# Bias rows rebuilt as three bfloat16 parts for the PE, and the last layer-norm pass on the Vector engine interleaved chunk by chunk

A Trainium2 kernel in raw Bass, reviewed for correctness before it was run.

## The reference

~~~python
import numpy as np
import jax
import jax.numpy as jnp
def _softmax(x, axis=-1):
    return jax.nn.softmax(x, axis=axis)
def _gelu(x):
    return jax.nn.gelu(x, approximate=True)
def _silu(x):
    return jax.nn.silu(x)
def _sigmoid(x):
    return jax.nn.sigmoid(x)
def _layernorm(x, axis=-1, eps=1e-05):
    m = jnp.mean(x, axis=axis, keepdims=True)
    v = jnp.var(x, axis=axis, keepdims=True)
    return (x - m) / jnp.sqrt(v + eps)
def _scatter_add(tgt, idx, src, axis=0):
    return tgt.at[idx].add(src)
def _segment_sum(src, seg, n):
    return jax.ops.segment_sum(src, seg, n)
kernel_name = 'mk_gnn_resnorm_d2_gnn_r32_5ad5a2'
def setup_inputs(seed: int=0):
    np.random.seed(seed)
    _w = jnp.asarray
    def _rec_inputs():
        import jax
        import jax.numpy as jnp
        _gk = jax.random.key(seed)
        x = -0.0008691 + 1 * jax.random.normal(jax.random.fold_in(_gk, 1), (50000, 128), jnp.float32)
        src = jax.random.randint(jax.random.fold_in(_gk, 2), (50000,), 0, 50000, jnp.int32)
        dst = jnp.minimum((50000 * jax.random.uniform(jax.random.fold_in(_gk, 3), (50000,)) ** 2.0).astype(jnp.int32), 49999)
        _o = jnp.argsort(dst, stable=True)
        src = src[_o]
        dst = dst[_o]
        edge_attr_128 = 0.000167468 + 1.0002 * jax.random.normal(jax.random.fold_in(_gk, 11), (50000, 128), jnp.float32)
        return (x, src, dst, edge_attr_128)
    x, src, dst, edge_attr_128 = _rec_inputs()
    def _L0_gnn_setup():
        import jax, jax.numpy as jnp
        import numpy as np
        N_NODES = 10000
        N_EDGES = 20000
        IN_DIM = 128
        OUT_DIM = 128
        key = jax.random.key(seed)
        k1, k2, k3 = jax.random.split(key, 3)
        x = jax.random.normal(k1, (N_NODES, IN_DIM), dtype=jnp.float32)
        edge_index = jax.random.randint(k2, (2, N_EDGES), 0, N_NODES, dtype=jnp.int64)
        W = jax.random.normal(k3, (IN_DIM, OUT_DIM), dtype=jnp.float32) * (1.0 / np.sqrt(IN_DIM))
        b = jnp.zeros((OUT_DIM,), dtype=jnp.float32)
        return {'x': x, 'edge_index': edge_index, 'W': W, 'b': b}
    _L0_gnn_all = _L0_gnn_setup()
    _L0_gnn_in = {k: v for k, v in _L0_gnn_all.items() if k in ('W', 'b')}
    del _L0_gnn_all
    def _L1_gnn_setup():
        import jax, jax.numpy as jnp
        import numpy as np
        N_NODES = 625
        N_EDGES = 10000
        D = 128
        LN_EPS = 1e-05
        key = jax.random.key(seed)
        k1, k2, k3, k4 = jax.random.split(key, 4)
        x = jax.random.normal(k1, (N_NODES, D), dtype=jnp.float32)
        edge_index = jax.random.randint(k2, (2, N_EDGES), 0, N_NODES, dtype=jnp.int64)
        edge_attr = jax.random.normal(k3, (N_EDGES, D), dtype=jnp.float32)
        W = jax.random.normal(k4, (3 * D, D), dtype=jnp.float32) / np.sqrt(3 * D)
        b = jnp.zeros((D,), dtype=jnp.float32)
        gamma = jnp.ones((D,), dtype=jnp.float32)
        beta = jnp.zeros((D,), dtype=jnp.float32)
        return {'x': x, 'edge_index': edge_index, 'edge_attr': edge_attr, 'W': W, 'b': b, 'gamma': gamma, 'beta': beta}
    _L1_gnn_all = _L1_gnn_setup()
    _L1_gnn_in = {k: v for k, v in _L1_gnn_all.items() if k in ('W', 'b', 'gamma', 'beta')}
    del _L1_gnn_all
    return {'x': x, 'src': src, 'dst': dst, 'edge_attr_128': edge_attr_128, 'L0_gnn_W': _L0_gnn_in['W'], 'L0_gnn_b': _L0_gnn_in['b'], 'L1_gnn_W': _L1_gnn_in['W'], 'L1_gnn_b': _L1_gnn_in['b'], 'L1_gnn_gamma': _L1_gnn_in['gamma'], 'L1_gnn_beta': _L1_gnn_in['beta']}
def reference(x, src, dst, edge_attr_128, L0_gnn_W, L0_gnn_b, L1_gnn_W, L1_gnn_b, L1_gnn_gamma, L1_gnn_beta):
    import jax
    import jax.numpy as jnp
    def _L0_gnn_ref(x, edge_index, W, b):
        import jax, jax.numpy as jnp
        import numpy as np
        N_NODES = 10000
        N_EDGES = 20000
        IN_DIM = 128
        OUT_DIM = 128
        n = x.shape[0]
        loop = jnp.arange(n, dtype=edge_index.dtype)
        src = jnp.concatenate([edge_index[0], loop])
        dst = jnp.concatenate([edge_index[1], loop])
        xw = x @ W
        ones = jnp.ones(dst.shape, dtype=x.dtype)
        deg = jax.ops.segment_sum(ones, dst, num_segments=n)
        dinv = jnp.where(deg > 0, jax.lax.rsqrt(deg), 0.0)
        norm = dinv[src] * dinv[dst]
        msg = xw[src] * norm[:, None]
        out = jax.ops.segment_sum(msg, dst, num_segments=n) + b
        return jax.nn.relu(out)
    def _L1_gnn_ref(x, edge_index, edge_attr, W, b, gamma, beta):
        import jax, jax.numpy as jnp
        import numpy as np
        N_NODES = 625
        N_EDGES = 10000
        D = 128
        LN_EPS = 1e-05
        row, col = (edge_index[0], edge_index[1])
        msg_in = jnp.concatenate([x[row], x[col], edge_attr], axis=-1)
        h = msg_in @ W + b
        mu = jnp.mean(h, axis=-1, keepdims=True)
        var = jnp.mean(jnp.square(h - mu), axis=-1, keepdims=True)
        h = (h - mu) * jax.lax.rsqrt(var + LN_EPS) * gamma + beta
        msg = jax.nn.relu(h)
        out = jax.ops.segment_sum(msg, row, num_segments=x.shape[0])
        return out
    edge_index = jnp.stack([src, dst])
    x = _layernorm(x + _L0_gnn_ref(x, edge_index, L0_gnn_W, L0_gnn_b), axis=-1)
    x = _layernorm(x + _L1_gnn_ref(x, edge_index, edge_attr_128, L1_gnn_W, L1_gnn_b, L1_gnn_gamma, L1_gnn_beta), axis=-1)
    return x
_drawn_inputs = setup_inputs
def setup_inputs(seed=0):
    import zlib
    import numpy as np
    out = dict(_drawn_inputs(seed))
    spreads = {'L0_gnn_b': (0.0, 0.1),
     'L1_gnn_b': (0.0, 0.1),
     'L1_gnn_gamma': (1.0, 0.2),
     'L1_gnn_beta': (0.0, 0.1)}
    factors = {}
    for name, (base, spread) in spreads.items():
        noise = np.random.default_rng([zlib.crc32(name.encode()), seed]).standard_normal(out[name].shape)
        drawn = base * np.exp(spread * noise) if base else spread * noise
        out[name] = jnp.asarray(drawn.astype(out[name].dtype))
    for name, factor in factors.items():
        out[name] = (out[name] * factor).astype(out[name].dtype)
    return out
~~~

## The kernel before

This version passed the check below.

Parts that the change does not touch are left out, as marked.

~~~python
from contextlib import ExitStack
import concourse.bass as bass
from concourse import mybir
F32 = mybir.dt.float32
F16 = mybir.dt.float16
I32 = mybir.dt.int32
ALU = mybir.AluOpType
ACT = mybir.ActivationFunctionType
P = 128
EPS = 1e-5
ROWS = 8
HALF = 4
SLOTS = 4
HOTS = 8
DEEP = 4
LOG_ROWS = 3
LOG_CHUNK = 10
def program(nc, x, src, dst, edge_attr, w0, b0, w1, b1, gamma, beta, out):
    n_nodes, D = x.shape
    n_edges = src.shape[0]
    chunk = P * ROWS
    chunks = -(-n_nodes // chunk)
    cols = chunks * ROWS
    tail_rows = n_nodes - (chunks - 1) * chunk
    tail_p = tail_rows // ROWS
    assert tail_p * ROWS == tail_rows and chunks % 2 == 1
    spare = -(-n_nodes // P) * P
    table_rows = spare + (1 + HALF) * P
# ... lines 29 to 32 left out
    def dram(name, rows=table_rows):
        return nc.dram_tensor(name, (rows, D), F32, kind="Internal").ap()
    x1_dram = dram("x1_dram", n_nodes)
    agg, osum = dram("agg"), dram("osum")
    with ExitStack() as ctx:
        def sb(name, shape, dt=F32):
            return ctx.enter_context(nc.sbuf_tensor(name, shape, dt))
        def psum(name, shape=(P, HALF, P)):
            return ctx.enter_context(nc.psum_tensor(name, list(shape), F32))
        def sem(name):
            return ctx.enter_context(nc.semaphore(name))
        def sems(name, n):
            return [sem(f"{name}{k}") for k in range(n)]
        ident = sb("ident", [P, P])
        earlier = sb("earlier", [P, HALF * P])
        zeros = sb("zeros", [P, ROWS * D])
        iota_i = sb("iota_i", [P, cols], I32)
        iota_h = sb("iota_h", [P, cols], F16)
        spare_i = sb("spare_i", [P, HALF], I32)
        spare_f = sb("spare_f", [P, HALF])
        own_i = sb("own_i", [P, 1], I32)
        own_f = sb("own_f", [P, 1])
        w0_sb = sb("w0_sb", [P, D])
        w1_sb = sb("w1_sb", [P, 3, D])
        b0_row = sb("b0_row", [1, HALF, D])
        b1_row = sb("b1_row", [1, HALF, D])
        ones_row = sb("ones_row", [1, P])
        gamma_sb = sb("gamma_sb", [P, D])
        beta_sb = sb("beta_sb", [P, D])
        eps_sb = sb("eps_sb", [P, 1])
        row_i = [sb("src_row_i", [P, HALF, P], I32), sb("dst_row_i", [P, HALF, P], I32)]
        row_f = [sb("src_row_f", [P, HALF, P]), sb("dst_row_f", [P, HALF, P])]
        key = [sb("src_key", [P, HALF * P]), sb("dst_key", [P, HALF * P])]
        safe = [sb("src_safe", [P, tiles], I32), sb("dst_safe", [P, tiles], I32)]
        key_i = sb("key_i", [P, tiles], I32)
        place_i = sb("place_i", [P, 3, tiles], I32)
        place = [sb("src_place", [P, 2, tiles]), sb("dst_place", [P, 2, tiles])]
        dinv = sb("dinv", [P, cols])
        root = sb("root", [P, cols])
        xin = [sb(f"xin{k}", [P, ROWS, D]) for k in range(SLOTS)]
        ain = [sb(f"ain{k}", [P, ROWS, D]) for k in range(SLOTS)]
        self_in = [sb(f"self_in{h}", [P, HALF, D]) for h in range(2)]
        dinv_s = [sb(f"dinv_s{h}", [P, HALF]) for h in range(2)]
        dout = [sb(f"dout{k}", [P, ROWS, D]) for k in range(SLOTS)]
        turned = [sb(f"turned{h}", [P, HALF, P]) for h in range(2)]
        stats = [sb(f"stats{h}", [P, ROWS, 6]) for h in range(2)]
        tmp = [sb(f"tmp{h}", [P, 4, ROWS]) for h in range(2)]
        mean = [sb(f"mean{h}", [P, ROWS]) for h in range(2)]
        spread = [sb(f"spread{h}", [P, ROWS]) for h in range(2)]
        dev = [sb(f"dev{h}", [P, ROWS]) for h in range(2)]
        rstd = [sb(f"rstd{h}", [P, ROWS]) for h in range(2)]
        hot_p = [sb(f"hot_p{k}", [P, P], F16) for k in range(HOTS)]
        hot_c = [sb(f"hot_c{k}", [P, cols], F16) for k in range(HOTS)]
# ... lines 86 to 91 left out
        to_spare = [sb(f"to_spare{g}", [P, HALF]) for g in range(2)]
        got_a = [[sb(f"got_a{g}_{k}", [P, D]) for k in range(HALF)] for g in range(DEEP)]
        got_b = [[sb(f"got_b{g}_{k}", [P, D]) for k in range(HALF)] for g in range(DEEP)]
        place_s = [sb(f"place_s{g}", [P, HALF]) for g in range(DEEP)]
        hot_t = [sb(f"hot_t{g}", [P, HALF, P]) for g in range(2)]
        junk = [sb(f"junk{k}", [P, cols]) for k in range(HALF)]
        weight = [sb(f"weight{g}", [P, HALF]) for g in range(2)]
        ea = [sb(f"ea{g}", [P, HALF, D]) for g in range(2)]
        in_t = [sb(f"in_t{w}", [P, HALF, P]) for w in range(3)]
        hid = [sb(f"hid{g}", [P, HALF, D]) for g in range(2)]
        hid2 = [sb(f"hid2{g}", [P, HALF, D]) for g in range(2)]
        msg = [sb(f"msg{g}", [P, HALF, D]) for g in range(2)]
        total = [sb(f"total{g}", [P, HALF, D]) for g in range(2)]
        bank = [psum(f"bank{k}") for k in range(8)]
        look = [bank[4 + k][:, :, :].rearrange("p a b -> p (a b)")[:, 0:cols] for k in range(HALF)]
        count_ps = bank[0][:, :, :].rearrange("p a b -> p (a b)")[:, 0:cols]
        s_iota, s_const, s_zero, s_weights = sem("s_iota"), sem("s_const"), sem("s_zero"), sem("s_weights")
        s_rows, s_rowf, s_turn_key = sem("s_rows"), sem("s_rowf"), sem("s_turn_key")
        s_dve, s_place = sem("s_dve"), sem("s_place")
        s_issued = sem("s_issued")
        s_hot, s_counted, s_root, s_dinv = sem("s_hot"), sem("s_counted"), sem("s_root"), sem("s_dinv")
        s_fill1, s_fill2 = sem("s_fill1"), sem("s_fill2")
        c_place, c_hot, c_look, c_pick, c_scaled = (
            sem(n) for n in ("c_place", "c_hot", "c_look", "c_pick", "c_scaled"))
        c_stage, c_got, c_turn, c_same, c_step, c_list, c_sum, c_total, c_put = (
            sem("c_stage"), sems("c_got", DEEP * HALF), sem("c_turn"), sem("c_same"), sem("c_step"), sem("c_list"),
            sem("c_sum"), sem("c_total"), sems("c_put", 2))
        d_sums, d_x, d_st = sems("d_sums", SLOTS), sems("d_xin", SLOTS), sems("d_st", SLOTS)
        d_stage, d_self, d_add, d_scaled, d_turn, d_turned, d_prod, d_pre, d_step, d_stat, d_dev, d_rstd, d_x1 = (
            sem(n) for n in ("d_stage", "d_self", "d_add", "d_scaled", "d_turn", "d_turned", "d_prod", "d_pre", "d_step",
                             "d_stat", "d_dev", "d_rstd", "d_x1"))
        e_ea, e_got, e_put = sems("e_ea", 2), sems("e_got", DEEP * HALF), sems("e_put", 2)
        e_stage, e_turn, e_same, e_step, e_list, e_sum, e_total = (
            sem(n) for n in ("e_stage", "e_turn", "e_same", "e_step", "e_list", "e_sum", "e_total"))
        e_in, e_ready, e_h, e_stat, e_mom, e_scaled, e_dev, e_rstd, e_norm, e_msg = (
            sem(n) for n in ("e_in", "e_ready", "e_h", "e_stat", "e_mom", "e_scaled", "e_dev", "e_rstd", "e_norm",
                             "e_msg"))
        f_sums, f_x, f_st = sems("f_sums", SLOTS), sems("f_xin", SLOTS), sems("f_st", SLOTS)
        f_add, f_step, f_stat, f_dev, f_rstd, f_out = (
            sem(n) for n in ("f_add", "f_step", "f_stat", "f_dev", "f_rstd", "f_out"))
        def over(eng, count, period, *parts):
            low, high = min(a for a, _ in parts), max(a for a, _ in parts)
            def step(n):
                for a, part in parts:
                    if 0 <= n + a < count:
                        part((n + a) % period, (n + a) // period)
# ... lines 138 to 151 left out
        def node_rows(table, c):
            if isinstance(c, int) and c == chunks - 1:
                return table[n_nodes - tail_rows:n_nodes, :].rearrange("(p r) d -> p r d", r=ROWS)
            return table[bass.ds(c * chunk, chunk), :].rearrange("(p r) d -> p r d", r=ROWS)
        def held(c):
            return tail_p if isinstance(c, int) and c == chunks - 1 else P
        def uses(k):
            return len(range(k, chunks, SLOTS))
        groups, units = 2 * rounds, 2 * chunks
        block = ctx.enter_context(nc.Block())
        @block.sync
        def _(sp):
            sp.wait_ge(s_iota, 2)
            for side, ids in enumerate((dst, src)):
                side = 1 - side
                for c in range(HALF):
                    t0, t1 = c * P, min((c + 1) * P, full_tiles)
                    sp.dma_start(row_i[side][0:t1 - t0, c, :],
                                 ids[t0 * P:t1 * P].rearrange("(t e) -> t e", e=P)).then_inc(s_rows, 16)
                at = full_tiles % P
                sp.dma_start(row_i[side][at:at + 1, HALF - 1, 0:tail_edges],
                             ids[full_tiles * P:n_edges].rearrange("(t e) -> t e", t=1)).then_inc(s_rows, 16)
            for to, of in ((w0_sb[:, :], w0), (w1_sb[:, :, :], w1.rearrange("(w p) d -> p w d", p=P)),
                           *((row[:, j, :], b.rearrange("(a d) -> a d", a=1))
                             for row, b in ((b0_row, b0), (b1_row, b1)) for j in range(HALF))):
                sp.dma_start(to, of).then_inc(s_weights, 16)
            for to, of in ((gamma_sb, gamma), (beta_sb, beta)):
                sp.dma_start(to[:, :], of.rearrange("(a d) -> a d", a=1).to_broadcast([P, D])).then_inc(s_weights, 16)
            def zero_chunk(table, i):
                return sp.dma_start(table[bass.ds(i * chunk, chunk), :].rearrange("(p r) d -> p r d", r=ROWS),
                                    zeros[:, :].rearrange("p (r d) -> p r d", d=D))
            def zero_spare(table):
                return sp.dma_start(table[chunks * chunk:table_rows, :],
                                    zeros[:, 0:(table_rows - chunks * chunk) // P * D])
            sp.wait_ge(s_zero, 1)
            with sp.Fori(0, chunks) as i:
                zero_chunk(agg, i).then_inc(s_fill1, 16)
            zero_spare(agg).then_inc(s_fill1, 16)
            zero_spare(osum).then_inc(s_fill2, 16)
            with sp.Fori(1, chunks + 1) as i:
                sp.wait_ge(c_sum, i * 2 - 1)
                zero_chunk(osum, i - 1).then_inc(s_fill2, 16)
            for s in c_put:
                sp.wait_ge(s, 16 * HALF * rounds)
            def load_d(k, i):
# ... lines 197 to 199 left out
                since(sp, d_x1, 2 * (c - SLOTS) + 2)
                sp.dma_start(xin[k][0:held(c), :, :], node_rows(x, c)).then_inc(d_x[k], 16)
            over(sp, chunks, SLOTS, (0, load_d))
            def load_e(g, r):
                n = r * 2 + g
# ... lines 205 to 219 left out
            def load_f(k, i):
# ... lines 221 to 223 left out
                since(sp, f_out, c - SLOTS + 1)
                sp.dma_start(xin[k][0:held(c), :, :], node_rows(x1_dram, c)).then_inc(f_x[k], 16)
            over(sp, chunks, SLOTS, (0, load_f))
            for k in range(SLOTS):
                sp.wait_ge(f_st[k], 16 * uses(k))
        @block.gpsimd
        def _(pool):
# ... lines 231 to 238 left out
            nc.gpsimd.memset(eps_sb[:, :], EPS).then_inc(s_const, 1)
            nc.gpsimd.memset(ones_row[:, :], 1.0).then_inc(s_const, 1)
            pool.wait_ge(s_const, 4)
            nc.gpsimd.affine_select(out=ident[:, :], in_=ident[:, :], compare_op=ALU.not_equal, fill=1.0, base=0,
# ... lines 243 to 247 left out
            def take(table, lists, staged, into, got, used, k):
                def part(g, r):
                    n = r * DEEP + g
                    if staged is not None and k == 0:
# ... lines 252 to 254 left out
                    nc.gpsimd.indirect_dma_start(
                        into[g][k][:, :], None, table, bass.IndirectOffsetOnAxis(lists[g][:, k:k + 1], 0),
                        bounds_check=n_nodes - 1, oob_is_err=True).then_inc(got[g * HALF + k], 16)
                return part
            def put(table, listed, copied, added, k):
                def part(g, r):
                    n, r, g = r * DEEP + g, r * (DEEP // 2) + g // 2, g % 2
                    if k == 0:
# ... lines 263 to 266 left out
                    nc.gpsimd.indirect_dma_start(
                        table, bass.IndirectOffsetOnAxis(give[g][:, k:k + 1], 0), total[g][:, k, :], None,
                        bounds_check=table_rows - 1, oob_is_err=True, compute_op=ALU.add).then_inc(added[g], 16)
                return part
            def first_put(g, r):
                if isinstance(r, int) and r == 0 and g == 0:
                    pool.wait_ge(s_fill1, 16 * (chunks + 1))
                put(agg, c_list, c_total, c_put, 0)(g, r)
            over(pool, groups, DEEP, (0, first_put), *((0, put(agg, c_list, c_total, c_put, k)) for k in range(1, HALF)),
                 *((3, take(x, take_a, c_stage, got_a, c_got, c_scaled, k)) for k in range(HALF)))
            def add_d(q, i):
# ... lines 278 to 281 left out
                nc.gpsimd.tensor_tensor(self_in[h][:, :, :], xin[k][:, part, :],
                                        dinv_s[h][:, :].unsqueeze(2).to_broadcast([P, HALF, D]),
                                        ALU.mult).then_inc(d_self, 1)
                if h == 0:
                    pool.wait_ge(d_sums[k], i * 16 + 16)
                pool.wait_ge(d_self, u + 1)
                nc.gpsimd.tensor_tensor(ain[k][:, part, :], ain[k][:, part, :], self_in[h][:, :, :],
                                        ALU.add).then_inc(d_add, 1)
            over(pool, units, 2 * SLOTS, (0, add_d))
            for k in range(SLOTS):
                pool.wait_ge(d_st[k], 16 * uses(k))
            pool.wait_ge(s_fill2, 16 * (chunks + 1))
            parts = []
            for k in range(HALF):
# ... lines 296 to 300 left out
            def add_f(k, i):
                pool.wait_ge(f_sums[k], i * 16 + 16)
                pool.wait_ge(f_x[k], i * 16 + 16)
                nc.gpsimd.tensor_tensor(xin[k][:, :, :], ain[k][:, :, :], xin[k][:, :, :], ALU.add).then_inc(f_add, 1)
            over(pool, chunks, SLOTS, (0, add_f))
        @block.tensor
        def _(pe):
# ... lines 308 to 320 left out
            def turn_keys(staged, compared, turn):
                def part(g, r):
                    n = r * DEEP + g
                    pe.wait_ge(staged, n + 1)
# ... lines 325 to 330 left out
            def sum_group(of, g, h, place_of):
                for t in range(HALF):
                    for j in range(t, HALF):
                        at = (j + 1) * P if j == t else t * P
                        last = nc.tensor.matmul(place_of[:, t, :], same[h][j][:, at:at + P], of[h][:, j, :],
                                                start=j == t, stop=j == HALF - 1)
                return last
            pe.wait_ge(s_root, 1)
            pe.wait_ge(s_dinv, 1)
            def turn_place(g, r):
# ... lines 341 to 343 left out
                for k in range(HALF):
                    last = nc.tensor.transpose(bank[2][:, k, :], place_s[g][:, k:k + 1].to_broadcast([P, P]),
                                               ident[:, :])
                last.then_inc(c_place, 1)
            def look_up(g, r):
                n = r * DEEP + g
                pe.wait_ge(c_hot, n + 1)
                since(pe, c_pick, n)
                for k in range(HALF):
                    last = nc.tensor.matmul(look[k], hot_t[g % 2][:, k, :], dinv[:, :], start=True, stop=True)
                last.then_inc(c_look, 1)
            def sum_c(g, r):
                n = r * DEEP + g
                pe.wait_ge(c_same, n + 1)
                pe.wait_ge(c_scaled, n + 1)
                since(pe, c_total, n)
                sum_group(hid, g, g % 2, bank[3]).then_inc(c_sum, 1)
            over(pe, groups, DEEP, (2, look_up), (3, turn_place), (0, sum_c), (3, turn_keys(c_stage, c_same, c_turn)))
            pe.wait_ge(s_weights, (4 + 2 * HALF) * 16)
            pe.wait_ge(c_same, groups)
            pe.wait_ge(c_total, groups)
            def turn_d(q, i):
                k, h, u = q // 2, q % 2, i * 2 * SLOTS + q
                pe.wait_ge(d_scaled, u + 1)
                since(pe, d_turned, u - 1)
                for j in range(HALF):
                    last = nc.tensor.transpose(bank[h][:, j, :], ain[k][:, h * HALF + j, :], ident[:, :])
                last.then_inc(d_turn, 1)
            def prod_d(q, i):
                h, u = q % 2, i * 2 * SLOTS + q
                pe.wait_ge(d_turned, u + 1)
                since(pe, d_pre, u - 1)
                for j in range(HALF):
                    nc.tensor.matmul(bank[2 + h][:, j, :], turned[h][:, j, :], w0_sb[:, :], start=j == 0, stop=False,
                                     skip_group_check=True)
                nc.tensor.matmul(bank[2 + h][:, :, :], ones_row[:, :], b0_row[:, :, :], start=False, stop=True,
                                 skip_group_check=True).then_inc(d_prod, 1)
            over(pe, units, 2 * SLOTS, (1, turn_d), (0, prod_d))
            pe.wait_ge(d_pre, units)
            def turn_in(g, r):
                n, v, h = r * DEEP + g, r * (DEEP // 2) + g // 2, g % 2
                since(pe, e_ready, n)
                for w, rows in enumerate((got_a, got_b)):
                    for k in range(HALF):
                        pe.wait_ge(e_got[g * HALF + k], r * 32 + 32)
                        nc.tensor.transpose(bank[4 + w][:, k, :], rows[g][k][:, :], ident[:, :])
                loads = 1
                if isinstance(n, int) and n >= groups - 2:
                    here = full_tiles - n * HALF
                    loads = (1 if here > 0 else 0) + (1 if 0 <= here < HALF and tail_edges else 0)
                pe.wait_ge(e_ea[h], v * 16 + loads * 16)
                for k in range(HALF):
                    last = nc.tensor.transpose(bank[6][:, k, :], ea[h][:, k, :], ident[:, :])
                last.then_inc(e_in, 1)
            def hidden(g, r):
                n = r * DEEP + g
                pe.wait_ge(e_ready, n + 1)
                since(pe, e_scaled, n)
                for k in range(HALF):
                    for w in range(3):
                        nc.tensor.matmul(bank[7][:, k, :], in_t[w][:, k, :], w1_sb[:, w, :],
                                         start=k == 0 and w == 0, stop=False, skip_group_check=True)
                last = nc.tensor.matmul(bank[7][:, :, :], ones_row[:, :], b1_row[:, :, :], start=False, stop=True,
                                        skip_group_check=True)
                last.then_inc(e_h, 1)
            def sum_e(g, r):
                n, g = r * DEEP + g, g % 2
                pe.wait_ge(e_msg, n + 1)
                since(pe, e_total, n - 1)
                sum_group(msg, g, g, bank[2 + g]).then_inc(e_sum, 1)
            over(pe, groups, DEEP, (1, hidden), (0, sum_e), (2, turn_keys(e_stage, e_same, e_turn)), (2, turn_in))
        @block.scalar
        def _(act):
            act.wait_ge(s_counted, tiles)
            nc.scalar.activation(root[:, :], count_ps, ACT.Sqrt, bias=1.0).then_inc(s_root, 1)
            def copy_sums(summed, added, copied, banks):
                def part(g, r):
                    g, r = g % 2, r * (DEEP // 2) + g // 2
                    act.wait_ge(summed, r * 2 + g + 1)
                    since(act, added[g], r * HALF * 16)
                    nc.scalar.copy(total[g][:, :, :], banks[g][:, :, :]).then_inc(copied, 1)
                return part
            def scale_c(g, r):
                n, h = r * DEEP + g, g % 2
# ... lines 428 to 442 left out
            def turned_d(q, i):
                h, u = q % 2, i * 2 * SLOTS + q
                act.wait_ge(d_turn, u + 1)
                since(act, d_prod, u - 1)
                nc.scalar.copy(turned[h][:, :, :], bank[h][:, :, :]).then_inc(d_turned, 1)
            def dev_d(q, i):
                h, u = q % 2, i * 2 * SLOTS + q
# ... lines 450 to 453 left out
            def store_d(q, i):
                k, h, c = q // 2, q % 2, i * SLOTS + q // 2
                if h == 1:
                    act.wait_ge(d_x1, i * 2 * SLOTS + q + 1)
                    act.dma_start(node_rows(x1_dram, c), dout[k][0:held(c), :, :]).then_inc(d_st[k], 16)
            over(act, units, 2 * SLOTS, (2, scale_d), (1, turned_d), (0, dev_d), (-2, store_d))
            def ready(g, r):
# ... lines 461 to 479 left out
            def dev_f(k, i):
                c = i * SLOTS + k
                act.wait_ge(f_stat, c + 1)
                since(act, f_rstd, c - 1)
                nc.scalar.activation(dev[k % 2][:, :], spread[k % 2][:, :], ACT.Sqrt, bias=eps_sb[:, :],
                                     scale=1.0 / D).then_inc(f_dev, 1)
            def store_f(k, i):
                c = i * SLOTS + k
                act.wait_ge(f_out, c + 1)
                act.dma_start(node_rows(out, c), dout[k][0:held(c), :, :]).then_inc(f_st[k], 16)
            over(act, chunks, SLOTS, (1, dev_f), (0, store_f))
        @block.vector
        def _(dve):
            made = [0]
            def link(ins):
                made[0] += 1
                ins.then_inc(s_dve, 1)
# ... lines 497 to 507 left out
            for side in range(2):
                dve.wait_ge(s_turn_key, side + 1)
                link(nc.vector.tensor_copy(key[side][:, 0:tiles],
                                           bank[1 + side][:, :, :].rearrange("p a b -> p (a b)")[:, 0:tiles]))
                link(nc.vector.tensor_scalar(safe[side][:, :], key[side][:, 0:tiles], float(n_nodes - 1), None,
                                             ALU.min))
            for side in range(2):
                link(nc.vector.tensor_copy(key_i[:, :], key[side][:, 0:tiles]))
                nc.vector.tensor_scalar(place_i[:, 0, :], key_i[:, :], LOG_ROWS, P - 1, ALU.arith_shift_right,
                                        ALU.bitwise_and)
                nc.vector.tensor_scalar(place_i[:, 1, :], key_i[:, :], LOG_CHUNK, None, ALU.arith_shift_right)
                link(nc.vector.tensor_scalar(place_i[:, 2, :], key_i[:, :], ROWS - 1, None, ALU.bitwise_and))
                nc.vector.tensor_copy(place[side][:, 0, :], place_i[:, 0, :])
                link(nc.vector.scalar_tensor_tensor(out=place[side][:, 1, :], in0=place_i[:, 1, :],
                                                    scalar=float(ROWS), in1=place_i[:, 2, :], op0=ALU.mult,
                                                    op1=ALU.add))
            def stage(key_side, lists, got, uses, compared, staged):
                def part(g, r):
                    n = r * DEEP + g
                    for k in range(HALF):
                        since(dve, got[g * HALF + k], r * uses * 16)
                    since(dve, compared, n - DEEP + 1)
                    for side, to in lists:
                        nc.vector.tensor_copy(to[g][:, :], safe[side][:, bass.ds(n * HALF, HALF)])
                    if key_side == 1:
                        nc.vector.tensor_copy(place_s[g][:, :], place[0][:, 0, bass.ds(n * HALF, HALF)])
                    nc.vector.tensor_copy(key_s[g][:, :], key[key_side][:, bass.ds(n * HALF, HALF)]).then_inc(
                        staged, 1)
                return part
            stage_c = stage(1, ((0, take_a),), c_got, 1, c_same, c_stage)
            for g in range(DEEP):
                stage_c(g, 0)
            def one_hot(k, i):
                t = i * HOTS + k
                if k % 4 == 0:
                    since(dve, s_counted, t - HOTS + 4)
                nc.vector.tensor_scalar(hot_p[k][:, :], iota_h[:, 0:P], place[1][:, 0, bass.ds(t, 1)], None,
                                        ALU.is_equal)
                nc.vector.tensor_scalar(hot_c[k][:, :], iota_h[:, :], place[1][:, 1, bass.ds(t, 1)], None,
                                        ALU.is_equal).then_inc(s_hot, 1)
            over(dve, tiles, HOTS, (0, one_hot))
            dve.wait_ge(s_root, 1)
            nc.vector.reciprocal(dinv[:, :], root[:, :]).then_inc(s_dinv, 1)
            dve.wait_ge(s_dinv, 1)
            def compare(turn, summed, compared):
                def part(g, r):
                    n, h = r * DEEP + g, g % 2
                    dve.wait_ge(turn, n + 1)
                    since(dve, summed, n - 1)
                    row = bank[h][:, :, :].rearrange("p a b -> p (a b)")
                    for j in range(HALF):
                        nc.vector.scalar_tensor_tensor(
                            out=same[h][j][:, 0:(j + 1) * P], in0=row[:, 0:(j + 1) * P], scalar=key_s[g][:, j:j + 1],
                            in1=earlier[:, (HALF - 1 - j) * P:HALF * P], op0=ALU.is_equal, op1=ALU.mult,
                            accum_out=before[h][:, j:j + 1])
                        last = nc.vector.tensor_scalar(same[h][j][:, (j + 1) * P:(j + 2) * P],
# ... lines 564 to 567 left out
            def rows_to_add(key_side, compared, stepped, added, listed):
                def part(g, r):
                    n, r, g = r * DEEP + g, r * (DEEP // 2) + g // 2, g % 2
                    keys = key[key_side][:, bass.ds(n * HALF, HALF)]
                    dve.wait_ge(compared, n + 1)
                    nc.vector.tensor_scalar(before[g][:, :], before[g][:, :], 1.0, None, ALU.min)
                    nc.vector.tensor_tensor(to_spare[g][:, :], spare_f[:, :], keys,
                                            ALU.subtract).then_inc(stepped, 1)
                    dve.wait_ge(stepped, n * 2 + 1)
                    nc.vector.tensor_tensor(to_spare[g][:, :], to_spare[g][:, :], before[g][:, :],
                                            ALU.mult).then_inc(stepped, 1)
                    dve.wait_ge(stepped, n * 2 + 2)
                    since(dve, added[g], r * HALF * 16)
                    nc.vector.tensor_tensor(give[g][:, :], to_spare[g][:, :], keys,
                                            ALU.add).then_inc(listed, 1)
                return part
            def moments(h, n, step, done, at, finished):
                m0, v0, m1, v1 = (stats[h][:, 0:n, c] for c in (1, 2, 4, 5))
                dve.wait_ge(done, at + step + 1)
                if step == 0:
                    nc.vector.tensor_tensor(tmp[h][:, 0, 0:n], m0, m1, ALU.add)
                    nc.vector.tensor_tensor(tmp[h][:, 1, 0:n], m0, m1, ALU.subtract)
                    nc.vector.tensor_tensor(tmp[h][:, 2, 0:n], v0, v1, ALU.add).then_inc(done, 1)
                elif step == 1:
                    nc.vector.tensor_scalar(mean[h][:, 0:n], tmp[h][:, 0, 0:n], 0.5, None, ALU.mult)
                    nc.vector.tensor_tensor(tmp[h][:, 3, 0:n], tmp[h][:, 1, 0:n], tmp[h][:, 1, 0:n],
                                            ALU.mult).then_inc(done, 1)
                else:
                    nc.vector.scalar_tensor_tensor(out=spread[h][:, 0:n], in0=tmp[h][:, 3, 0:n], scalar=D / 4.0,
                                                   in1=tmp[h][:, 2, 0:n], op0=ALU.mult,
                                                   op1=ALU.add).then_inc(finished, 1)
            def hot_places(g, r):
                n, h = r * DEEP + g, g % 2
                dve.wait_ge(c_place, n + 1)
                since(dve, c_look, n - 1)
                nc.vector.tensor_scalar(hot_t[h][:, :, :], bank[2][:, :, :], own_f[:, 0:1], None,
                                        ALU.is_equal).then_inc(c_hot, 1)
            def pick(g, r):
                n, h = r * DEEP + g, g % 2
# ... lines 607 to 618 left out
            def residual(q, i):
# ... lines 620 to 623 left out
                nc.vector.scalar_tensor_tensor(
                    out=xin[k][:, part, :], in0=bank[2 + h][:, :, :], scalar=0.0, in1=xin[k][:, part, :], op0=ALU.max,
                    op1=ALU.add).then_inc(d_pre, 1)
            def stats_d(q, i):
                k, h, u = q // 2, q % 2, i * 2 * SLOTS + q
# ... lines 629 to 632 left out
            def rstd_d(q, i):
                h, u = q % 2, i * 2 * SLOTS + q
                dve.wait_ge(d_dev, u + 1)
                nc.vector.reciprocal(rstd[h][:, 0:HALF], dev[h][:, 0:HALF]).then_inc(d_rstd, 1)
            def normal_d(j):
                def part(q, i):
                    k, h, u = q // 2, q % 2, i * 2 * SLOTS + q
                    if j == 0:
# ... lines 641 to 648 left out
            def stage_d(q, i):
# ... lines 650 to 652 left out
                nc.vector.tensor_copy(dinv_s[h][:, :], dinv[:, bass.ds(u * HALF, HALF)]).then_inc(d_stage, 1)
            def moments_d(step):
                def part(q, i):
                    moments(q % 2, HALF, step, d_step, (i * 2 * SLOTS + q) * 3, d_stat)
                return part
            over(dve, units, 2 * SLOTS, (3, stage_d), (0, residual), (-1, rstd_d), (0, stats_d), (-1, normal_d(0)), (-1, normal_d(1)),
                 (0, moments_d(0)), (-1, normal_d(2)), (0, moments_d(1)), (-1, normal_d(3)), (0, moments_d(2)))
            def normal_e(g, r):
# ... lines 661 to 668 left out
                for k in range(HALF):
                    last = nc.vector.scalar_tensor_tensor(
                        out=hid[g][:, k, :], in0=bank[7][:, k, :], scalar=mean[g][:, k:k + 1], in1=gamma_sb[:, :],
                        op0=ALU.subtract, op1=ALU.mult)
                last.then_inc(e_scaled, 1)
                dve.wait_ge(e_dev, n + 1)
                nc.vector.reciprocal(rstd[g][:, 0:HALF], dev[g][:, 0:HALF]).then_inc(e_rstd, 1)
                dve.wait_ge(e_rstd, n + 1)
                dve.wait_ge(e_scaled, n + 1)
                since(dve, e_msg, n - 1)
                for k in range(HALF):
                    last = nc.vector.scalar_tensor_tensor(
                        out=hid2[g][:, k, :], in0=hid[g][:, k, :], scalar=rstd[g][:, k:k + 1], in1=beta_sb[:, :],
                        op0=ALU.mult, op1=ALU.add)
                last.then_inc(e_norm, 1)
            over(dve, groups, DEEP, (0, normal_e), (0, rows_to_add(0, e_same, e_step, e_put, e_list)),
                 (1, compare(e_turn, e_sum, e_same)),
                 (4, stage(0, ((0, take_a), (1, take_b)), e_got, 2, e_same, e_stage)))
            def stats_f(k, i):
                c = i * SLOTS + k
                dve.wait_ge(f_add, c + 1)
                for j in range(ROWS):
                    last = nc.vector.bn_stats(stats[k % 2][:, j, :], xin[k][:, j, :])
                last.then_inc(f_step, 1)
                for step in range(3):
                    moments(k % 2, ROWS, step, f_step, c * 3, f_stat)
            def normal_f(k, i):
                c = i * SLOTS + k
                dve.wait_ge(f_dev, c + 1)
                nc.vector.reciprocal(rstd[k % 2][:, :], dev[k % 2][:, :]).then_inc(f_rstd, 1)
                dve.wait_ge(f_rstd, c + 1)
                since(dve, f_st[k], i * 16)
                for j in range(ROWS):
                    last = nc.vector.tensor_scalar(dout[k][:, j, :], xin[k][:, j, :], mean[k % 2][:, j:j + 1],
                                                   rstd[k % 2][:, j:j + 1], ALU.subtract, ALU.mult)
                last.then_inc(f_out, 1)
            over(dve, chunks, SLOTS, (1, stats_f), (0, normal_f))
_INS = ["x", "src", "dst", "edge_attr_128", "L0_gnn_W", "L0_gnn_b", "L1_gnn_W", "L1_gnn_b", "L1_gnn_gamma",
        "L1_gnn_beta"]
def kernel(**inputs):
    import numpy as np
    import concourse.bacc as bacc
    from concourse import mybir as _mybir
    from concourse.bass_utils import run_bass_kernel_spmd
    nc = bacc.Bacc("TRN2", target_bir_lowering=False, num_devices=1)
    arrays, args = {}, []
    for name in _INS:
        a = np.ascontiguousarray(inputs[name])
        arrays[f"in_{name}"] = a
        args.append(nc.dram_tensor(f"in_{name}", a.shape, _mybir.dt.from_np(a.dtype), kind="ExternalInput").ap())
    result = nc.dram_tensor("out_x", inputs["x"].shape, _mybir.dt.float32, kind="ExternalOutput").ap()
    program(nc, *args, result)
    r = run_bass_kernel_spmd(nc, [arrays], core_ids=[0])
    return r.results[0]["out_x"]
~~~

## The change

The bias of each layer enters its PSUM accumulation group through a ones-row matmul. That matmul is moved from fp32 to bfloat16 operands. To keep fp32 accuracy, the Vector engine splits each bias into high, middle and low bfloat16 parts on three partitions, and a K=3 matmul against ones adds them back together. In the final normalisation, the reciprocal, the statistics, the moment steps and the normalising writes of neighbouring chunks are interleaved, so that semaphore round trips are covered by other work.

~~~diff
--- before.py
+++ after.py
@@ -2,8 +2,9 @@
 import concourse.bass as bass
 from concourse import mybir
 F32 = mybir.dt.float32
 F16 = mybir.dt.float16
+BF16 = mybir.dt.bfloat16
 I32 = mybir.dt.int32
 ALU = mybir.AluOpType
 ACT = mybir.ActivationFunctionType
 P = 128
@@ -53,11 +54,15 @@
         own_i = sb("own_i", [P, 1], I32)
         own_f = sb("own_f", [P, 1])
         w0_sb = sb("w0_sb", [P, D])
         w1_sb = sb("w1_sb", [P, 3, D])
-        b0_row = sb("b0_row", [1, HALF, D])
-        b1_row = sb("b1_row", [1, HALF, D])
-        ones_row = sb("ones_row", [1, P])
+        bias = [sb(f"bias{n}", [3, HALF, D]) for n in range(2)]
+        bias_hi = sb("bias_hi", [3, HALF * D], BF16)
+        bias_part = [sb(f"bias_part{n}", [3, HALF * D]) for n in range(3)]
+        bias_sum = sb("bias_sum", [3, HALF * D])
+        bias_row = [sb(f"bias_row{n}", [3, HALF * D], BF16) for n in range(2)]
+        is_row = sb("is_row", [P, 3])
+        ones_row = sb("ones_row", [3, P], BF16)
         gamma_sb = sb("gamma_sb", [P, D])
         beta_sb = sb("beta_sb", [P, D])
         eps_sb = sb("eps_sb", [P, 1])
         row_i = [sb("src_row_i", [P, HALF, P], I32), sb("dst_row_i", [P, HALF, P], I32)]
@@ -106,8 +111,9 @@
         look = [bank[4 + k][:, :, :].rearrange("p a b -> p (a b)")[:, 0:cols] for k in range(HALF)]
         count_ps = bank[0][:, :, :].rearrange("p a b -> p (a b)")[:, 0:cols]
         s_iota, s_const, s_zero, s_weights = sem("s_iota"), sem("s_const"), sem("s_zero"), sem("s_weights")
         s_rows, s_rowf, s_turn_key = sem("s_rows"), sem("s_rowf"), sem("s_turn_key")
+        s_bias = sem("s_bias")
         s_dve, s_place = sem("s_dve"), sem("s_place")
         s_issued = sem("s_issued")
         s_hot, s_counted, s_root, s_dinv = sem("s_hot"), sem("s_counted"), sem("s_root"), sem("s_dinv")
         s_fill1, s_fill2 = sem("s_fill1"), sem("s_fill2")
@@ -171,10 +177,10 @@
                 at = full_tiles % P
                 sp.dma_start(row_i[side][at:at + 1, HALF - 1, 0:tail_edges],
                              ids[full_tiles * P:n_edges].rearrange("(t e) -> t e", t=1)).then_inc(s_rows, 16)
             for to, of in ((w0_sb[:, :], w0), (w1_sb[:, :, :], w1.rearrange("(w p) d -> p w d", p=P)),
-                           *((row[:, j, :], b.rearrange("(a d) -> a d", a=1))
-                             for row, b in ((b0_row, b0), (b1_row, b1)) for j in range(HALF))):
+                           *((row[:, j, :], b.rearrange("(a d) -> a d", a=1).to_broadcast([3, D]))
+                             for row, b in ((bias[0], b0), (bias[1], b1)) for j in range(HALF))):
                 sp.dma_start(to, of).then_inc(s_weights, 16)
             for to, of in ((gamma_sb, gamma), (beta_sb, beta)):
                 sp.dma_start(to[:, :], of.rearrange("(a d) -> a d", a=1).to_broadcast([P, D])).then_inc(s_weights, 16)
             def zero_chunk(table, i):
@@ -359,8 +365,9 @@
                 since(pe, c_total, n)
                 sum_group(hid, g, g % 2, bank[3]).then_inc(c_sum, 1)
             over(pe, groups, DEEP, (2, look_up), (3, turn_place), (0, sum_c), (3, turn_keys(c_stage, c_same, c_turn)))
             pe.wait_ge(s_weights, (4 + 2 * HALF) * 16)
+            pe.wait_ge(s_bias, 1)
             pe.wait_ge(c_same, groups)
             pe.wait_ge(c_total, groups)
             def turn_d(q, i):
                 k, h, u = q // 2, q % 2, i * 2 * SLOTS + q
@@ -375,9 +382,9 @@
                 since(pe, d_pre, u - 1)
                 for j in range(HALF):
                     nc.tensor.matmul(bank[2 + h][:, j, :], turned[h][:, j, :], w0_sb[:, :], start=j == 0, stop=False,
                                      skip_group_check=True)
-                nc.tensor.matmul(bank[2 + h][:, :, :], ones_row[:, :], b0_row[:, :, :], start=False, stop=True,
+                nc.tensor.matmul(bank[2 + h][:, :, :], ones_row[:, :], bias_row[0][:, :], start=False, stop=True,
                                  skip_group_check=True).then_inc(d_prod, 1)
             over(pe, units, 2 * SLOTS, (1, turn_d), (0, prod_d))
             pe.wait_ge(d_pre, units)
             def turn_in(g, r):
@@ -402,9 +409,9 @@
                 for k in range(HALF):
                     for w in range(3):
                         nc.tensor.matmul(bank[7][:, k, :], in_t[w][:, k, :], w1_sb[:, w, :],
                                          start=k == 0 and w == 0, stop=False, skip_group_check=True)
-                last = nc.tensor.matmul(bank[7][:, :, :], ones_row[:, :], b1_row[:, :, :], start=False, stop=True,
+                last = nc.tensor.matmul(bank[7][:, :, :], ones_row[:, :], bias_row[1][:, :], start=False, stop=True,
                                         skip_group_check=True)
                 last.then_inc(e_h, 1)
             def sum_e(g, r):
                 n, g = r * DEEP + g, g % 2
@@ -533,8 +540,26 @@
                         nc.vector.tensor_copy(place_s[g][:, :], place[0][:, 0, bass.ds(n * HALF, HALF)])
                     nc.vector.tensor_copy(key_s[g][:, :], key[key_side][:, bass.ds(n * HALF, HALF)]).then_inc(
                         staged, 1)
                 return part
+            dve.wait_ge(s_weights, (4 + 2 * HALF) * 16)
+            for m in range(3):
+                last = nc.vector.tensor_scalar(is_row[:, m:m + 1], own_f[:, :], float(m), None, ALU.is_equal)
+            link(last)
+            for b in range(2):
+                rest = bias[b][:, :, :].rearrange("p a b -> p (a b)")
+                for m in range(2):
+                    link(nc.vector.tensor_copy(bias_hi[:, :], rest))
+                    link(nc.vector.tensor_copy(bias_part[m][:, :], bias_hi[:, :]))
+                    to = bias_part[2] if m == 1 else bias_sum
+                    link(nc.vector.tensor_tensor(to[:, :], rest, bias_part[m][:, :], ALU.subtract))
+                    rest = to[:, :]
+                link(nc.vector.tensor_scalar(bias_sum[:, :], bias_part[0][:, :], is_row[0:3, 0:1], None, ALU.mult))
+                for m in (1, 2):
+                    link(nc.vector.scalar_tensor_tensor(
+                        out=bias_sum[:, :], in0=bias_part[m][:, :], scalar=is_row[0:3, m:m + 1], in1=bias_sum[:, :],
+                        op0=ALU.mult, op1=ALU.add))
+                link(nc.vector.tensor_copy(bias_row[b][:, :], bias_sum[:, :]))
             stage_c = stage(1, ((0, take_a),), c_got, 1, c_same, c_stage)
             for g in range(DEEP):
                 stage_c(g, 0)
             def one_hot(k, i):
@@ -689,21 +714,29 @@
                 dve.wait_ge(f_add, c + 1)
                 for j in range(ROWS):
                     last = nc.vector.bn_stats(stats[k % 2][:, j, :], xin[k][:, j, :])
                 last.then_inc(f_step, 1)
-                for step in range(3):
-                    moments(k % 2, ROWS, step, f_step, c * 3, f_stat)
-            def normal_f(k, i):
-                c = i * SLOTS + k
-                dve.wait_ge(f_dev, c + 1)
+            def moments_f(step):
+                def part(k, i):
+                    moments(k % 2, ROWS, step, f_step, (i * SLOTS + k) * 3, f_stat)
+                return part
+            def rstd_f(k, i):
+                dve.wait_ge(f_dev, i * SLOTS + k + 1)
                 nc.vector.reciprocal(rstd[k % 2][:, :], dev[k % 2][:, :]).then_inc(f_rstd, 1)
-                dve.wait_ge(f_rstd, c + 1)
-                since(dve, f_st[k], i * 16)
-                for j in range(ROWS):
-                    last = nc.vector.tensor_scalar(dout[k][:, j, :], xin[k][:, j, :], mean[k % 2][:, j:j + 1],
-                                                   rstd[k % 2][:, j:j + 1], ALU.subtract, ALU.mult)
-                last.then_inc(f_out, 1)
-            over(dve, chunks, SLOTS, (1, stats_f), (0, normal_f))
+            def normal_f(js):
+                def part(k, i):
+                    if js[0] == 0:
+                        dve.wait_ge(f_rstd, i * SLOTS + k + 1)
+                        since(dve, f_st[k], i * 16)
+                    for j in js:
+                        last = nc.vector.tensor_scalar(dout[k][:, j, :], xin[k][:, j, :], mean[k % 2][:, j:j + 1],
+                                                       rstd[k % 2][:, j:j + 1], ALU.subtract, ALU.mult)
+                    if js[-1] == ROWS - 1:
+                        last.then_inc(f_out, 1)
+                return part
+            over(dve, chunks, SLOTS, (0, rstd_f), (1, stats_f), (0, normal_f((0, 1))), (1, moments_f(0)),
+                 (0, normal_f((2, 3))), (1, moments_f(1)), (0, normal_f((4, 5))), (1, moments_f(2)),
+                 (0, normal_f((6, 7))))
 _INS = ["x", "src", "dst", "edge_attr_128", "L0_gnn_W", "L0_gnn_b", "L1_gnn_W", "L1_gnn_b", "L1_gnn_gamma",
         "L1_gnn_beta"]
 def kernel(**inputs):
     import numpy as np
~~~

## The check

The check is the build for the chip, then a run in the instruction-level simulator with its race detector on. The run must end, and the outputs must be finite and agree with the reference within bounds. The ways it can end:

A. it passes
B. a data race: two accesses to the same memory (SBUF, PSUM or DRAM) that nothing orders, a PSUM bank conflict among them
C. a semaphore race: a wait that different increments can meet, or an increment or clear that is not ordered with a wait and can change what the wait sees
D. deadlock or hang: instructions wait on each other for ever, whether the build finds the cycle, the simulator stops, or the run times out
E. NaN or inf turns up in an output or on the way
F. wrong values: finite, but they differ from the reference by more than the check allows
G. a read of memory that was never written or still holds another tile's data, or an access out of bounds
H. the build refuses the kernel: no space, an operand or instruction that the hardware rules do not allow, or a check of the builder such as low-precision accumulation
I. the chip stops the program with an error

## The review, before the run

**Bias hand-over from Vector to PE (highest risk).** `bias_row[0]` and `bias_row[1]` are written by the Vector engine and read by the PE in `prod_d` and `hidden`. The change creates `s_bias = sem("s_bias")` for this edge and adds `pe.wait_ge(s_bias, 1)` before `turn_d`.

The wait needs one increment from somewhere. The last writer of the rows is `link(nc.vector.tensor_copy(bias_row[b][:, :], bias_sum[:, :]))`. `link` increments `s_dve`, as its visible line `ins.then_inc(s_dve, 1)` says. No `.then_inc(s_bias, ...)` follows that loop or appears anywhere in the diff.

The left-out lines are untouched by the change, and the name is new in this version, so they cannot contain it. The hunk offsets also add up: 18 lines are added in the Vector block, and all 18 are shown. Across the whole program `s_bias` receives 0 increments against a wait for 1.

**Consequence.** The PE finishes the first gather and sum phase, passes `s_weights` at 192, and then stops for good at the `s_bias` wait. `d_turn` stays 0, so the scalar engine's `turned_d` waits on it. `d_prod` and `d_pre` never move, so the Vector engine stops in the d phase. SP's `load_d` stops at `d_turn`, and the Pool engine's `add_d` runs out of loaded chunks. No other engine can release the PE.

**Weight loads.** There are 2 weight DMAs, 2×4 bias DMAs, and gamma and beta. That is 12×16 = 192, which equals `(4 + 2 * HALF) * 16`. The new Vector wait on the same count is safe: SP issues these DMAs after only `s_iota`, before its `s_zero` and `c_sum` waits.

**Split arithmetic.** Part 0 is the bf16 rounding of the bias, part 1 the rounding of the remainder, and part 2 what is left. `is_row` compares `own_f` with 0, 1 and 2. `own_f` must hold the partition number, because `hot_places` depends on that. Each of partitions 0 to 2 therefore keeps its own part. The final cast rounds only part 2, so the sum is close to fp32.

**Same-engine ordering in the split.** Every dependent step goes through `link`, which the existing key code already relies on for read-after-write. The three `is_row` writes share one link on the last, the same pattern as `place_i`. Reuse of `bias_hi`, `bias_part` and `bias_sum` for the second bias is chained the same way.

**Partitions.** All SBUF inputs of the new Vector operations start at partition 0.

**Bias matmul.** Both operands are bf16 with K=3. The moving operand is [3, 512] and the output is [128, 4, 128]: 512 fp32 values, one bank. It uses `start=False`, so it adds onto columns the earlier matmuls wrote. The flat moving shape against a 3-D output is a small build risk.

**SBUF space.** The new tensors need about 15.6 KB per partition and replace about 4.6 KB. A count of the visible tensors plus an estimate for the hidden ones gives about 200 KB, under the roughly 213 KB usable.

**Final pass.** `f_step` still gets one increment from `stats_f` and one each from moment steps 0 and 1, so 3 per chunk against `at = c * 3`. `f_stat`, `f_rstd` and `f_out` get one each.
- `mean` and `rstd` alternate by chunk parity, and `normal_f` of chunk c−1 precedes the writes for chunk c+1.
- `spread` is overwritten for chunk c+1 only after `rstd_f` of chunk c−1 has waited on `f_dev`.
- `dout` is guarded by `since(dve, f_st[k], i * 16)` at the first pair of rows.

This part is sound, although the run never reaches it.

**NaN, wrong values, races.** The PE never reads `bias_row`, and everything before the stop is the old, passing code plus the linked split.

**Least trust:** `pe.wait_ge(s_bias, 1)`, which has no producer.

A 2%, B 1%, C 1%, D 92%, E 0.5%, F 0.5%, G 0.5%, H 2%, I 0.5%

Forecast: D.

## The result

The version deadlocked.

~~~text
DeadlockException: Deadlock detected!
simulate(): machine quiescent with 27 timeline(s) still parked — deadlock:
  core 0 I-2372: parked on SemWait { wait: SyncWait { sync_type: semaphore, id: 107, ant_name: Some("s_bias"), wait_mode: sem_ge_imm, wait_value: Some(1), wait_reg: None }, receive_overhead_ns: 12 }
  core 0 I-3812: parked on SemWait { wait: SyncWait { sync_type: semaphore, id: 163, ant_name: Some("d_turn"), wait_mode: sem_ge_imm, wait_value: Some(1), wait_reg: None }, receive_overhead_ns: 8 }
  core 0 I-3814: parked on DeviceAcquire { device: Engine { engine: Activation, component: WAIT_STAGE }, role: OTHER, parts: DeviceParts { mask: 65535, mode: 0 } }
  core 0 I-3815: parked on DeviceAcquire { device: Engine { engine: Activation, component: WAIT_STAGE }, role: OTHER, parts: DeviceParts { mask: 65535, mode: 0 } }
  core 0 I-3816: parked on DeviceAcquire { device: Engine { engine: Activation, component: WAIT_STAGE }, role: OTHER, parts: DeviceParts { mask: 65535, mode: 0 } }
  core 0 I-3817: parked on DeviceAcquire { device: Engine { engine: Activation, component: WAIT_STAGE }, role: OTHER, parts: DeviceParts { mask: 65535, mode: 0 } }
  core 0 I-3819: parked on DeviceAcquire { device: Engine { engine: Activation, component: WAIT_STAGE }, role: OTHER, parts: DeviceParts { mask: 65535, mode: 0 } }
  core 0 I-3821: parked on DeviceAcquire { device: Engine { engine: Activation, component: WAIT_STAGE }, role: OTHER, parts: DeviceParts { mask: 65535, mode: 0 } }
  core 0 I-3823: parked on DeviceAcquire { device: Engine { engine: Activation, component: WAIT_STAGE }, role: OTHER, parts: DeviceParts { mask: 65535, mode: 0 } }
  core 0 I-3824: parked on DeviceAcquire { device: Engine { engine: Activation, component: WAIT_STAGE }, role: OTHER, parts: DeviceParts { mask: 65535, mode: 0 } }
  core 0 I-5782: parked on SemWait { wait: SyncWait { sync_type: semaphore, id: 165, ant_name: Some("d_prod"), wait_mode: sem_ge_imm, wait_value: Some(1), wait_reg: None }, receive_overhead_ns: 7 }
  core 0 I-5784: parked on DeviceAcquire { device: Engine { engine: DVE, component: WAIT_STAGE }, role: OTHER, parts: DeviceParts { mask: 65535, mode: 0 } }
  core 0 I-5785: parked on DeviceAcquire { device: Engine { engine: DVE, component: WAIT_STAGE }, role: OTHER, parts: DeviceParts { mask: 65535, mode: 0 } }
  core 0 I-5786: parked on DeviceAcquire { device: Engine { engine: DVE, component: WAIT_STAGE }, role: OTHER, parts: DeviceParts { mask: 65535, mode: 0 } }
  core 0 I-5787: 
~~~

## The repair

A later version passed the same check. Against the failing version:

~~~diff
--- before.py
+++ after.py
@@ -360,19 +360,19 @@
                 last.then_inc(c_look, 1)
             def sum_c(g, r):
                 n = r * DEEP + g
                 pe.wait_ge(c_same, n + 1)
                 pe.wait_ge(c_scaled, n + 1)
                 since(pe, c_total, n)
                 sum_group(hid, g, g % 2, bank[3]).then_inc(c_sum, 1)
             over(pe, groups, DEEP, (2, look_up), (3, turn_place), (0, sum_c), (3, turn_keys(c_stage, c_same, c_turn)))
             pe.wait_ge(s_weights, (4 + 2 * HALF) * 16)
-            pe.wait_ge(s_bias, 1)
+            pe.wait_ge(s_bias, 2)
             pe.wait_ge(c_same, groups)
             pe.wait_ge(c_total, groups)
             def turn_d(q, i):
                 k, h, u = q // 2, q % 2, i * 2 * SLOTS + q
                 pe.wait_ge(d_scaled, u + 1)
                 since(pe, d_turned, u - 1)
                 for j in range(HALF):
                     last = nc.tensor.transpose(bank[h][:, j, :], ain[k][:, h * HALF + j, :], ident[:, :])
                 last.then_inc(d_turn, 1)
@@ -552,19 +552,20 @@
                     link(nc.vector.tensor_copy(bias_part[m][:, :], bias_hi[:, :]))
                     to = bias_part[2] if m == 1 else bias_sum
                     link(nc.vector.tensor_tensor(to[:, :], rest, bias_part[m][:, :], ALU.subtract))
                     rest = to[:, :]
                 link(nc.vector.tensor_scalar(bias_sum[:, :], bias_part[0][:, :], is_row[0:3, 0:1], None, ALU.mult))
                 for m in (1, 2):
                     link(nc.vector.scalar_tensor_tensor(
                         out=bias_sum[:, :], in0=bias_part[m][:, :], scalar=is_row[0:3, m:m + 1], in1=bias_sum[:, :],
                         op0=ALU.mult, op1=ALU.add))
-                link(nc.vector.tensor_copy(bias_row[b][:, :], bias_sum[:, :]))
+                nc.vector.tensor_copy(bias_row[b][:, :], bias_sum[:, :]).then_inc(s_bias, 1)
+                dve.wait_ge(s_bias, b + 1)
             stage_c = stage(1, ((0, take_a),), c_got, 1, c_same, c_stage)
             for g in range(DEEP):
                 stage_c(g, 0)
             def one_hot(k, i):
                 t = i * HOTS + k
                 if k % 4 == 0:
                     since(dve, s_counted, t - HOTS + 4)
                 nc.vector.tensor_scalar(hot_p[k][:, :], iota_h[:, 0:P], place[1][:, 0, bass.ds(t, 1)], None,
                                         ALU.is_equal)
~~~

## Which parts matter

Each of these was run through the same check:

- only the part of the repair at lines 369 to 369 (from `pe.wait_ge(s_bias, 1)`) of the failing version: deadlocked, as before
- only the part of the repair at lines 561 to 561 (from `link(nc.vector.tensor_copy(bias_row[b][:, :], bias_sum[:, :]))`) of the failing version: passed the check

## Why

The change creates a semaphore, `s_bias = sem("s_bias")`, and a wait on it, `pe.wait_ge(s_bias, 1)`, but no instruction that raises it.

The PE's wait stands for the hand-over of `bias_row[0]` and `bias_row[1]` from the Vector engine. The last write of each row is `link(nc.vector.tensor_copy(bias_row[b][:, :], bias_sum[:, :]))`. `link` raises another semaphore: `ins.then_inc(s_dve, 1)`. Over both trips of the `b` loop `s_bias` gets 0 increments, against a wait for 1.

The order of events follows from the code and the message.

1. In PE code the wait comes after the first gather-and-sum phase and after `pe.wait_ge(s_weights, (4 + 2 * HALF) * 16)`. It comes before `turn_d` and `prod_d`. The PE stops there: `parked on SemWait` on `s_bias`, value 1.
2. `turn_d` is what raises `d_turn`. On the scalar engine, `turned_d` waits for `d_turn` at `u + 1`, which is 1 for u = 0. The message shows a wait on `d_turn` for 1, with Activation entries parked on `WAIT_STAGE`.
3. `prod_d` is what raises `d_prod`, later in PE code than the stopped wait. The message shows a wait on `d_prod` for 1, with DVE entries parked behind it.

There is no cycle. The printed message shows two engines waiting for the PE, and the PE waits for an event that nothing produces. The Vector engine is parked on `d_prod`, in the phase that `over(dve, units, ...)` runs. That lies after the bias loop in its code, so it had already issued the row writes. The work was done and the signal was missing.

The repair at line 561 removes the fault. It writes `nc.vector.tensor_copy(bias_row[b][:, :], bias_sum[:, :]).then_inc(s_bias, 1)`, so `s_bias` reaches 1 and then 2. Alone it passed the check. This is a cure: the wait now has a real producer attached to the instruction that completes the data. `dve.wait_ge(s_bias, b + 1)` in the same part holds the Vector engine until the copy has finished, since the copy no longer goes through `link`. The second bias overwrites `bias_sum`, which that copy reads.

The part at line 369 raises the PE's wait from 1 to 2. Alone it deadlocked as before, because 0 is below 2 as well as below 1. It is not needed for the check.

With line 561 alone the PE waits only for the first row by name, yet the second row is still ordered. `stage_c` follows the bias loop in Vector code, so it follows `dve.wait_ge(s_bias, 2)`. The PE waits for it in `turn_keys(c_stage, c_same, c_turn)`, through `pe.wait_ge(staged, n + 1)`, before it reaches the `s_bias` wait. A wait for 2 states the hand-over of both rows directly and does not lean on that chain.

The three-part split of the bias, the bf16 matmul and the interleaved final pass have nothing to do with the deadlock. The repair changes how the last copy of the split signals and none of their arithmetic, and all passed with it.

The evidence does not settle whether deleting the PE's wait would also have passed (not run). The message is cut off, so where SP and Pool were parked is not shown.

## On a chip

It would hang on a chip as well: the PE would wait for a semaphore that no instruction in the program raises, and the execute would end in a timeout. This rests on the code and on the Trainium skill's "Debugging Trainium Hangs", which lists unsatisfiable semaphore waits among the causes of kernel-level hangs; it was not run there.

## The review in hindsight

The review was right in letter and cause. The deciding step was to take the new semaphore and ask for its producer: "No `.then_inc(s_bias, ...)` follows that loop or appears anywhere in the diff."

It then closed the one way out, that an increment might sit in left-out lines. Those lines are untouched and the name is new. The hunk header `-533,8 +540,26` accounts for 18 added lines, all of them shown.

Its account of the consequence matches the message for `s_bias`, `d_turn` and `d_prod`. What it says of SP and Pool lies beyond the printed part of the message, and the reason it gives for Pool is doubtful. `add_d` reads `dinv_s`, which `stage_d` writes three units ahead of `residual`; with `residual` stopped at unit 0 only units 0 to 3 are staged, so Pool would lack a staged unit before it lacked a loaded chunk. It cleared the split arithmetic, the K=3 matmul and the final pass, and the passing run with line 561 alone bears all three out.

## What to carry to other kernels

When a change adds a semaphore, list its increments and its waits side by side before reading anything else; a wait with no increment stops its engine for good, and then the engines that depend on it. A helper that signals on the caller's behalf may raise a different semaphore from the one the consumer waits on, so read which one it raises. Raising the number in a wait cannot help while the count stays at 0: attach the increment to the instruction that finishes the data.
